# Two multi-head attention layers and a LoRA-adapted feed-forward layer

A Trainium2 kernel in raw Bass, and a series of changes to it. Each change is traced through the code, then its result is given.

Each attention layer works through 16 groups of four heads, whose query and key rows sit in one of three slots of SBUF. For a later group the tensor engine computes score pieces into three rotating banks of `ps_m`, and the vector engine reduces each to row maxima; the pool engine splits the negated maxima into two parts, which are turned by a matmul and sent by DMA into the query rows as a shift. For the current group, `scores` fills `ps_s`, the scalar engine writes exponentials to `p_sb`, and `values` accumulates numerators and denominators in `ps_o`. Semaphore counts order the engines: `piece_ready` and `piece_taken` for `ps_m`, `score_ready` and `exp_done` for `ps_s`, `pv_done` and `out_copied` for `p_sb` and `ps_o`. The tensor engine interleaves pieces that are needed later, mostly those of later groups, with the units of the current one.

## The inputs

The reference program's inputs, by name, type and shape:

~~~text
L0_attn_a_hidden_states: float32 [2, 1024, 512]
L0_attn_a_Wq: float32 [512, 512]
L0_attn_a_Wc: float32 [512, 64]
L0_attn_a_Wk: float32 [64, 512]
L0_attn_a_Wv: float32 [64, 512]
L0_attn_a_Wo: float32 [512, 512]
L0_attn_b_w_attn: float32 [512, 1536]
L0_attn_b_b_attn: float32 [1536]
L0_attn_b_w_proj: float32 [512, 512]
L0_attn_b_b_proj: float32 [512]
L0_ffn_lora_A: float32 [8, 16, 512]
L0_ffn_lora_B: float32 [8, 512, 16]
L0_ffn_W: float32 [512, 512]
L0_ffn_bias: float32 [512]
L0_ffn_lora_weights: float32 [8]
~~~

## The kernel

This version passes the check below. Parts that the changes do not touch are left out, as marked.

~~~python
from contextlib import ExitStack
import numpy as np
import concourse.bass as bass
from concourse import mybir
ALU = mybir.AluOpType
ACT = mybir.ActivationFunctionType
AX = mybir.AxisListType
BF16 = mybir.dt.bfloat16
F32 = mybir.dt.float32
F32R = mybir.dt.float32r
P = 128
B, S, D = 2, 1024, 512
H, DH = 32, 16
LATENT = 64
RANKS = 128
T = B * S
TILES = T // P
CHUNK = 512
NC = T // CHUNK
TPC = CHUNK // P
KC = D // P
GH = 4
GPB = H // GH
NG = B * GPB
GD = GH * DH
VW = 32
EPS = 1e-5
LORA_SCALE = 2.0
NEG = -1e30
LOWEST = -3e38
BANKS = 8
Q_PARTS = (0, 0, 1)
K_PARTS = (0, 1, 0)
SROWS = DH * len(Q_PARTS)
SHIFT_ROWS = 2
ALIBI_ROWS = 2
PAIR = 2
ROW_TILE = P // PAIR
SLOTS = 3
def wait_past(e, sem, value):
    if value > 0:
        e.wait_ge(sem, value)
class Slot:
    QK_WORDS = 2 * (GH // PAIR) * S
    V_WORDS = 8 * GH * VW
# ... lines 46 to 53 left out
    def load_q_row(self, e, r, tile, q_d, g, loaded):
        row = ROW_TILE * tile + DH * r
        heads = q_d[Q_PARTS[r], bass.ds(g * 2 * GD, 2 * GD), :].rearrange("(n e d) t -> e d n t", e=PAIR, d=DH)
        e.dma_start(self.q[row:row + DH, :, :, :].rearrange("d a n t -> d (a n) t").bitcast(F32),
                    heads[tile]).then_inc(loaded, 16)
    def load_k_row(self, e, r, tile, k_d, g, loaded):
        row = ROW_TILE * tile + DH * r
        heads = k_d[K_PARTS[r], bass.ds(g * GD, GD), :].rearrange("(n e d) t -> e d n t", e=PAIR, d=DH)
        e.dma_start(self.k[row:row + DH, :, :].bitcast(F32), heads[tile]).then_inc(loaded, 16)
    def load_q(self, e, q_d, g, loaded):
        for r in range(len(Q_PARTS)):
            for tile in range(PAIR):
                self.load_q_row(e, r, tile, q_d, g, loaded)
    def load_alibi(self, e, alibi_d, g, loaded):
        for tile in range(PAIR):
            row = ROW_TILE * tile + SROWS
            e.dma_start(self.k[row:row + self.al, :, :].bitcast(F32),
                        alibi_d[bass.ds((g * PAIR + tile) * self.al, self.al), :].rearrange("w (n t) -> w n t", t=S)
                        ).then_inc(loaded, 16)
    def load_k(self, e, k_d, g, alibi_d, loaded):
        for r in range(len(K_PARTS)):
            for tile in range(PAIR):
                self.load_k_row(e, r, tile, k_d, g, loaded)
        if self.al:
            self.load_alibi(e, alibi_d, g, loaded)
    def load_v(self, e, v_d, g, loaded):
        e.dma_start(self.v[:, :, :], v_d[bass.ds(g * P, P), :].rearrange("p (k c) -> p k c", k=8)
                    ).then_inc(loaded, 16)
    def set_rows(self, e, ones_d, done):
        ones = ones_d[:, :].rearrange("w (n t) -> w n t", t=S)
        for tile in range(PAIR):
            row = ROW_TILE * tile
            e.dma_start(self.k[row + self.crow:row + self.rows, :, :].bitcast(F32), ones).then_inc(done, 16)
            if self.al:
                e.dma_start(self.q[row + SROWS:row + self.crow, :, :, :].rearrange("w a n t -> w (a n t)").bitcast(F32),
                            ones_d[:, :]).then_inc(done, 16)
    def count_loads(self, nc, ctx, name):
        self.all_loaded = ctx.enter_context(nc.semaphore(f"{name}_loaded"))
    def load_share(self, e, i, q_d, k_d, v_d, alibi_d, ones_d):
        rows = len(Q_PARTS) * PAIR
        if i < rows:
            r, tile = divmod(i, PAIR)
            self.load_q_row(e, r, tile, q_d, 0, self.all_loaded)
            self.load_k_row(e, r, tile, k_d, 0, self.all_loaded)
        elif i == rows:
            self.load_v(e, v_d, 0, self.all_loaded)
        else:
            self.set_rows(e, ones_d, self.all_loaded)
            if self.al:
                self.load_alibi(e, alibi_d, 0, self.all_loaded)
    def wait_loaded(self, e):
        own_rows = PAIR * (3 if self.al else 1)
        e.wait_ge(self.all_loaded, 16 * (PAIR * (len(Q_PARTS) + len(K_PARTS)) + 1 + own_rows))
def attention(nc, tag, causal, scale, consts, q_d, k_d, v_d, o_d, z_d, alibi_d, ones_d, first, more, output, late, to_split):
    units = [(qh, kt) for qh in range(2) for kt in range((4 * (qh + 1)) if causal else 8)]
    NU = len(units)
    pieces = []
    for qh in range(2):
        for pair in range(GH // PAIR):
            for qt in range(4 * qh, 4 * qh + 4):
                for half in range(2):
                    n = min(CHUNK, P * (qt + 1) - CHUNK * half) if causal else CHUNK
                    if n > 0:
                        pieces += [(pair, e, qt, half, n) for e in range(PAIR)]
    NPC = len(pieces)
    PPU = NPC // NU
    NPH = PPU * sum(qh == 0 for qh, _ in units)
    AHEAD = PPU * (13 if causal else 11)
    columns = [CHUNK - (max(0, P * kt - CHUNK * qh) if causal else 0) for qh, kt in units]
    before_unit = [2 * round(NPC * sum(columns[:u]) / sum(columns) / 2) for u in range(NU + 1)]
    crow, rows = first.crow, first.rows
    ROWS_H = GH * 4
    TURNED = SHIFT_ROWS * ROWS_H
    TPU = 2
    NT = NU * TPU
    NP = 4
    MXB = 3
    K_LOAD = 16 * PAIR * (len(K_PARTS) + (1 if causal else 0))
    LOAD = 16 * PAIR * len(Q_PARTS) + K_LOAD
    SETS = 16 * (SLOTS - 1) * PAIR * (2 if causal else 1)
    SHIFT = 16 * PAIR
    ITEMS = NPC + 2
    first_of = {qh: min(u for u in range(NU) if units[u][0] == qh) for qh in range(2)}
    last_of = {qh: max(u for u in range(NU) if units[u][0] == qh) for qh in range(2)}
    def item(g, i):
        if g == 0 and i < PPU:
            return i
        return g * ITEMS + (i - 1 if i < PPU else i if i < NPH + PPU else i + 1)
    def turned_item(g, qh):
        if qh == 0:
            return g * ITEMS + (NPH + PPU)
        if g == NG - 1:
            return NG * ITEMS - 1
        return g * ITEMS + (ITEMS - 1 + PPU)
    def bank_of(g, i):
        return item(g, i) % MXB
    def turned_bank(g, qh):
        return turned_item(g, qh) % MXB
    with ExitStack() as ctx:
        def sb(name, shape, dt):
            return ctx.enter_context(nc.sbuf_tensor(f"{tag}_{name}", shape, dt))
        def sem(name):
            return ctx.enter_context(nc.semaphore(f"{tag}_{name}"))
# ... lines 157 to 171 left out
        ps_s = ctx.enter_context(nc.psum_tensor(f"{tag}_ps_s", [P, 4, CHUNK], F32))
        ps_m = ctx.enter_context(nc.psum_tensor(f"{tag}_ps_m", [P, MXB, CHUNK], F32))
        ps_o = ctx.enter_context(nc.psum_tensor(f"{tag}_ps_o", [P, CHUNK], F32))
# ... lines 175 to 190 left out
        shift_loaded = sem("shift_loaded")
        score_ready = sem("score_ready")
        exp_done = sem("exp_done")
        if causal:
            masks_loaded = sem("masks_loaded")
        pv_done = sem("pv_done")
        out_copied = sem("out_copied")
        block = ctx.enter_context(nc.Block())
        @block.gpsimd
        def _(pool):
            pool.memset(zeros[:, :], 0.0).then_inc(zeroed, 1)
            pool.wait_ge(zeroed, 1)
            slots[1].load_k(pool, k_d, 1, alibi_d, first_loaded[0])
            def split(columns):
                return columns.rearrange("p (e n) -> p e n", e=PAIR)
            def parts_of_maxima(g, qh):
                pool.wait_ge(negated, g * 2 + (qh + 1))
                if (g, qh) != (0, 0):
                    before = turned_item(g, 0) if qh else turned_item(g - 1, 1)
                    pool.wait_ge(piece_taken, before + 1)
                pool.tensor_tensor(cparts[:, :, 0, :], split(negm[:, :]), split(zeros[:, :]),
                                   ALU.subtract).then_inc(high_ready, 1)
                pool.wait_ge(high_ready, g * 2 + (qh + 1))
                pool.tensor_tensor(cparts[:, :, 1, :], split(negm[:, :]), cparts[:, :, 0, :].bitcast(F32),
                                   ALU.subtract).then_inc(parts_ready, 1)
            for qh in range(2):
                parts_of_maxima(0, qh)
            slots[2].load_k(pool, k_d, 2, alibi_d, first_loaded[1])
            for to, source in late:
                pool.dma_start(to, source).then_inc(late_loaded, 16)
            for g in range(1, NG):
                for qh in range(2):
                    parts_of_maxima(g, qh)
            pool.wait_ge(late_loaded, 16 * len(late))
            for n, (whole, high, low_part) in enumerate(to_split):
                pool.wait_ge(w_high_ready, n + 1)
                pool.tensor_tensor(low_part[:, :, :], whole[:, :, :], high[:, :, :].bitcast(F32),
                                   ALU.subtract).then_inc(w_split, 1)
            if to_split:
                pool.wait_ge(w_split, len(to_split))
        @block.sync
        def _(sp):
            def load(g, j):
                slots[j].load_q(sp, q_d, g, qk_loaded[j])
                slots[j].load_k(sp, k_d, g, alibi_d, qk_loaded[j])
                slots[j].load_v(sp, v_d, g, v_loaded[j])
            def shift_rows(g, j, qh):
                sp.wait_ge(piece_taken, turned_item(g, qh) + 1)
                for tile in range(PAIR):
                    row, n = ROW_TILE * tile + crow, TURNED // PAIR
                    sp.dma_start(slots[j].q[row:row + SHIFT_ROWS, qh, :, :].rearrange("w n t -> w (n t)").rearrange(
                                     "w (n t) -> w n t", t=P).bitcast(F32),
                                 cturned[tile * n:(tile + 1) * n, :]).then_inc(shift_loaded, 16)
            def store(s, qh):
                sp.wait_ge(out_copied, 2 * s + qh + 1)
                sp.dma_start(z_d[qh, bass.ds(s * GH, GH), :], o_sb[DH:P:VW, qh, :]).then_inc(out_stored[qh], 16)
                half = slice(qh * CHUNK, (qh + 1) * CHUNK)
                for h in range(GH):
                    sp.dma_start(o_d[bass.ds(s * GD + h * DH, DH), half],
                                 o_sb[VW * h:VW * h + DH, qh, :]).then_inc(out_stored[qh], 16)
            def step(s, j, ahead=True, loads=True):
                shift_rows(s, j, 1)
                if s == NG - 2:
                    for qh in range(2):
                        sp.wait_ge(out_stored[qh], output.STORES * s)
                    output.load_denominators(sp, 0)
                if s == NG - 1:
                    output.store_reciprocals(sp, 0)
                    output.load(sp, 0)
                if loads:
                    sp.wait_ge(pv_done, s * NU)
                    load(s + (SLOTS - 1), (j + SLOTS - 1) % SLOTS)
                store(s, 0)
                if ahead:
                    shift_rows(s + 1, (j + 1) % SLOTS, 0)
                store(s, 1)
            if causal:
                sp.dma_start(masks[:, :], consts["masks_d"]).then_inc(masks_loaded, 16)
            for g in range(1, SLOTS):
                slots[g].set_rows(sp, ones_d, rows_set)
            for g in range(1, SLOTS):
                slots[g].load_q(sp, q_d, g, qk_loaded[g])
                slots[g].load_v(sp, v_d, g, v_loaded[g])
            shift_rows(0, 0, 0)
            for s in range(NG):
                step(s, s % SLOTS, ahead=s + 1 < NG, loads=0 < s < NG - SLOTS + 1)
        @block.tensor
        def _(pe):
            def loads(g):
                return g // SLOTS + (1 if g % SLOTS else 0)
            def add_mask(to, mask, row):
                tile = slice(row, row + ROW_TILE)
                for half in range(2):
                    pe.matmul(to[:, half * ROW_TILE:(half + 1) * ROW_TILE], mask[tile, half, :], half_ident[tile, :],
                              start=(half == 0), stop=False, skip_group_check=True)
            def maxima(g, j, i):
                pair, e, qt, half, keys = pieces[i]
                if i == 0:
                    if causal and g == 0:
                        pe.wait_ge(masks_loaded, 16)
                    if j:
                        pe.wait_ge(rows_set, SETS)
                        pe.wait_ge(first_loaded[j - 1], K_LOAD)
                    wait_past(pe, qk_loaded[j], loads(g) * LOAD - (K_LOAD if j else 0))
                if e == 0:
                    wait_past(pe, piece_taken, item(g, i + 1) + (1 - MXB))
                row = ROW_TILE * e
                q = slots[j].q[row:row + crow, qt // 4, pair, qt % 4 * P:(qt % 4 + 1) * P]
                k = slots[j].k[row:row + crow, pair, half * CHUNK:half * CHUNK + keys]
                diagonal = causal and half == qt // 4
                if diagonal:
                    add_mask(ps_m[:, bank_of(g, i), keys - P:keys], mask_of_query, row)
                pe.matmul(ps_m[:, bank_of(g, i), 0:keys], q, k, start=not diagonal, stop=True,
                          skip_group_check=diagonal).then_inc(piece_ready, 1)
            def turn_maxima(g, qh):
                pe.wait_ge(parts_ready, g * 2 + (qh + 1))
                pe.wait_ge(piece_taken, turned_item(g, qh) + (1 - MXB))
                pe.matmul(ps_m[0:TURNED, turned_bank(g, qh), 0:P],
                          cparts[:, :, :, :].rearrange("p e w n -> p (e w n)").bitcast(F32),
                          consts["ident"][:, :], start=True, stop=True).then_inc(piece_ready, 1)
            def ahead(s, j, lo, hi):
                for x in range(lo, hi):
                    past, i = divmod(x, NPC)
                    g, slot = s + past, (j + past) % SLOTS
                    if g < NG:
                        maxima(g, slot, i)
                    if i == PPU - 1 and 0 < g <= NG:
                        turn_maxima(g - 1, 1)
                    if i == NPH + PPU - 1 and g < NG:
                        turn_maxima(g, 0)
            def scores(s, j, u, pair):
                qh, kt = units[u]
                off = max(0, P * kt - CHUNK * qh) if causal else 0
                diagonal = causal and P * kt >= CHUNK * qh
                if u == first_of[qh] and pair == 0:
                    pe.wait_ge(shift_loaded, s * (2 * SHIFT) + SHIFT * (qh + 1))
                wait_past(pe, exp_done, s * NT + (2 * u + pair - 1))
                for e in range(PAIR):
                    row = ROW_TILE * e
                    k = slots[j].k[row:row + rows, pair, kt * P:(kt + 1) * P]
                    q = slots[j].q[row:row + rows, qh, pair, off:CHUNK]
                    if diagonal:
                        add_mask(ps_s[:, PAIR * pair + e, off:off + P], mask_of_key, row)
                    mm = pe.matmul(ps_s[:, PAIR * pair + e, off:CHUNK], k, q, start=not diagonal, stop=True,
                                   skip_group_check=diagonal)
                mm.then_inc(score_ready, 1)
            def values(s, j, u):
                qh, kt = units[u]
                off = max(0, P * kt - CHUNK * qh) if causal else 0
                pe.wait_ge(exp_done, s * NT + (2 * u + 2))
                if u == 0:
                    wait_past(pe, v_loaded[j], loads(s) * 16)
                if u == first_of[qh]:
                    wait_past(pe, out_copied, 2 * s + qh)
                for h in range(GH):
                    mm = pe.matmul(ps_o[VW * h:VW * (h + 1), off:CHUNK], slots[j].v[:, kt, VW * h:VW * (h + 1)],
                                   p_sb[:, (2 * u + h // 2) % NP, h % 2, off:CHUNK],
                                   start=(u == first_of[qh]), stop=(u == last_of[qh]))
                mm.then_inc(pv_done, 1)
            def step(s, j):
                for u in range(NU):
                    lo, hi = AHEAD + before_unit[u], AHEAD + before_unit[u + 1]
                    cut = lo + PAIR * ((hi - lo + PAIR) // (2 * PAIR))
                    scores(s, j, u, 0)
                    ahead(s, j, lo, cut)
                    scores(s, j, u, 1)
                    if u:
                        values(s, j, u - 1)
                    ahead(s, j, cut, hi)
                values(s, j, NU - 1)
            ahead(0, 0, 0, AHEAD)
            for s in range(NG):
                step(s, s % SLOTS)
        @block.scalar
        def _(act):
            def copy_out(s, qh):
                act.wait_ge(pv_done, s * NU + (last_of[qh] + 1))
                wait_past(act, out_stored[qh], s * output.STORES)
                act.activation(o_sb[:, qh, :], ps_o[:, :], ACT.Copy).then_inc(out_copied, 1)
            def step(s):
                for u, (qh, kt) in enumerate(units):
                    off = max(0, P * kt - CHUNK * qh) if causal else 0
                    wait_past(act, pv_done, s * NU + (u - 1))
                    for pair in range(2):
                        act.wait_ge(score_ready, s * NT + (2 * u + pair + 1))
                        act.activation(p_sb[:, (2 * u + pair) % NP, :, off:CHUNK],
                                       ps_s[:, 2 * pair:2 * pair + 2, off:CHUNK], ACT.Exp,
                                       scale=scale).then_inc(exp_done, 1)
                    if u == last_of[0] + 1:
                        copy_out(s, 0)
                copy_out(s, 1)
            for s in range(NG):
                step(s)
                if s == NG - 3 and to_split:
                    act.wait_ge(late_loaded, 16 * len(late))
                    for whole, high, _ in to_split:
                        act.activation(high[:, :, :], whole[:, :, :], ACT.Copy).then_inc(w_high_ready, 1)
        @block.vector
        def _(dve):
            def reduce_piece(g, i):
                pair, e, qt, half, keys = pieces[i]
                at = e * (ROWS_H // PAIR) + pair * 4 + qt % 4
                to, from_ = mxp[:, qt // 4, at, half:half + 1], ps_m[:, bank_of(g, i), 0:keys]
                dve.wait_ge(piece_ready, item(g, i) + 1)
                dve.tensor_reduce(to, from_, AX.X, ALU.max).then_inc(piece_taken, 1)
            def negated_maxima(g, qh):
                dve.wait_ge(piece_taken, item(g, (NPH, NPC)[qh] - 1) + 1)
                wait_past(dve, parts_ready, g * 2 + qh)
                dve.tensor_reduce(negm[:, :], mxp[:, qh, :, :], AX.X, ALU.max, negate=True).then_inc(negated, 1)
            def copy_turned(g, qh):
                dve.wait_ge(piece_ready, turned_item(g, qh) + 1)
                wait_past(dve, shift_loaded, g * (2 * SHIFT) + SHIFT * qh)
                dve.tensor_copy(cturned[:, :], ps_m[0:TURNED, turned_bank(g, qh), 0:P]).then_inc(piece_taken, 1)
            def ahead(s, lo, hi):
                for x in range(lo, hi):
                    past, i = divmod(x, NPC)
                    g = s + past
                    if g < NG:
                        reduce_piece(g, i)
                    if i == PPU - 1 and 0 < g <= NG:
                        copy_turned(g - 1, 1)
                    if g < NG:
                        if i == NPH + PPU - 1:
                            copy_turned(g, 0)
                        if i + 1 in (NPH, NPC):
                            negated_maxima(g, int(i + 1 == NPC))
# ... lines 417 to 424 left out
def bank_plan(tasks):
    return {task: (n % BANKS, n // BANKS) for n, task in enumerate(tasks)}
class Banks:
    def __init__(self, nc, ctx, tag, tasks):
        self.place = bank_plan(tasks)
        self.done = 0
        assert len(self.place) == len(tasks)
        self.ps = ctx.enter_context(nc.psum_tensor(f"{tag}_ps", [P, BANKS, CHUNK], F32))
        self.filled = ctx.enter_context(nc.semaphore(f"{tag}_filled"))
        self.drained = [ctx.enter_context(nc.semaphore(f"{tag}_drained{b}")) for b in range(BANKS)]
    def out(self, task):
        return self.ps[:, self.place[task][0], :]
    def wait_empty(self, pe, task):
        bank, before = self.place[task]
        if before:
            pe.wait_ge(self.drained[bank], before)
    def wait_full(self, e, task):
        bank, before = self.place[task]
        e.wait_ge(self.filled, before * BANKS + bank + 1)
    def wait_drained(self, e, task):
        bank, before = self.place[task]
        e.wait_ge(self.drained[bank], before + 1)
    def fill(self, task):
        bank, before = self.place[task]
        assert before * BANKS + bank == self.done, task
        self.done += 1
        return self.filled
    def drain(self, task):
        return self.drained[self.place[task][0]]
PARTS = 4
# ... lines 455 to 465 left out
def stored_counts(uses):
    return 16 * (uses + uses // 2)
def wait_first_batch(sp, parts_stored, v_stored):
    for i in range(PARTS):
        sp.wait_ge(parts_stored[i], stored_counts(2 * 2 * KC // PARTS))
    for i in range(2):
        sp.wait_ge(v_stored[i], 16 * TPC)
def split_products(pe, out, lhs, rhs, pieces):
    steps = [(kc, a, b) for kc in range(pieces) for a, b in ((0, 0), (0, 1), (1, 0))]
    for n, (kc, a, b) in enumerate(steps):
        mm = pe.matmul(out, lhs[a](kc), rhs[b](kc), start=(n == 0), stop=(n == len(steps) - 1))
    return mm
class Norm:
    def __init__(self, nc, ctx, tag, x_sb, consts):
        def sb(name, shape):
            return ctx.enter_context(nc.sbuf_tensor(f"{tag}_{name}", shape, F32))
        def sem(name):
            return ctx.enter_context(nc.semaphore(f"{tag}_{name}"))
# ... lines 484 to 494 left out
    def vector(self, dve, nth, c, turned=None):
        base = nth * 2 * TPC
        for t in range(TPC):
            dve.bn_stats(self.stats[:, t, :], self.x_sb[:, c * TPC + t, :]).then_inc(self.steps, 1)
        for t in range(TPC):
            dve.wait_ge(self.steps, base + t + 1)
# ... lines 501 to 509 left out
    def gpsimd(self, pool, nth):
        pool.wait_ge(self.var_ready, nth + 1)
        pool.tensor_tensor(self.rstd[:, :], self.var[:, :], self.minus_half[:, 0:TPC],
                           ALU.pow).then_inc(self.rstd_ready, 1)
    def transposes(self, pe, banks, nth, tasks, ident):
        for kc, task in enumerate(tasks):
            banks.wait_empty(pe, task)
            for t in range(TPC):
                if kc == 0:
                    pe.wait_ge(self.xn_ready, nth * TPC + t + 1)
                mm = pe.transpose(banks.out(task)[:, t * P:(t + 1) * P],
                                  self.xn[:, t, kc * P:(kc + 1) * P], ident[:, :])
            mm.then_inc(banks.fill(task), 1)
def project_a(nc, env, first):
    x_sb, w, consts = env["x_sb"], env["w"], env["consts"]
# ... lines 525 to 535 left out
    MIX = 3
    CONSTS = 16 * 2
    PT = 2 * KC
    def plain(i):
        return (w_raw if i < KC else plain_q)[:, i % KC, :]
    def plain_task(c, i):
        return ("k", c, i) if i < KC else ("q", c, i - KC)
    w_raw = w["proj"]
    with ExitStack() as ctx:
        def sb(name, shape, dt=F32):
            return ctx.enter_context(nc.sbuf_tensor(f"pa_{name}", shape, dt))
        def sem(name):
            return ctx.enter_context(nc.semaphore(f"pa_{name}"))
# ... lines 549 to 585 left out
        def _(sp):
            for name in ("ident", "minus_half"):
                sp.dma_start(consts[name][:, :], env["ins"][name]).then_inc(consts_loaded, 16)
            for c in range(NC):
                sp.dma_start(x_sb[:, c * TPC:(c + 1) * TPC, :],
# ... lines 591 to 615 left out
            for c in range(NC):
                b, half = c // 2, c % 2
                def store_v():
                    for t in range(TPC):
                        n = c * TPC + t
                        banks.wait_drained(sp, ("v", c, t))
                        sp.dma_start(
                            env["va_d"].rearrange("(g p) (k c) -> p g k c", p=P, k=8)[
                                :, b * GPB:(b + 1) * GPB, half * TPC + t, :],
                            vt[:, n % 2, :, :].rearrange("p (g h) c -> p g (h c)", h=GH)).then_inc(v_stored[n % 2], 16)
                store_v()
                for i in range(PT):
# ... lines 628 to 631 left out
                    if c == 2:
                        if i == 0:
                            wait_first_batch(sp, parts_stored, v_stored)
                            sp.wait_ge(late_loaded, 16 * (len(late) + 1))
                        first.load_share(sp, i, env["qa_d"], env["ka_d"], env["va_d"], None, env["ones"])
                    if c == 0 and i == 0:
                        for dst, src in late:
                            sp.dma_start(dst, src).then_inc(late_loaded, 16)
                        sp.dma_start(w["bqk"][:, :], env["b_attn"][0:2 * D].rearrange("(m p) -> p m", p=P),
                                     allow_slow_non_contiguous=True).then_inc(late_loaded, 16)
            for i in range(PARTS):
                sp.wait_ge(parts_stored[i], stored_counts(NC * PT // PARTS))
            for i in range(2):
                sp.wait_ge(v_stored[i], 16 * (NC * TPC // 2))
            sp.wait_ge(late_loaded, 16 * (len(late) + 1))
            first.wait_loaded(sp)
        @block.tensor
        def _(pe):
# ... lines 650 to 652 left out
            for ot in range(KC):
                mm = pe.transpose(banks.out("loraB")[:, ot * P:(ot + 1) * P], lora_b[:, ot, :], ident[:, :])
            mm.then_inc(banks.fill("loraB"), 1)
            banks.wait_drained(pe, "loraB")
            pe.wait_ge(w_loaded, 16)
            for kc in range(KC):
# ... lines 659 to 662 left out
                mm = pe.matmul(out, lora_a[:, kc * P:(kc + 1) * P], lora_bt[:, :], start=False, stop=True,
                               skip_group_check=True)
                mm.then_inc(banks.fill(("fold", kc)), 1)
            norm.transposes(pe, banks, 0, turn_tasks[0], ident)
            pe.wait_ge(attn_loaded, 64)
            pe.wait_ge(w_split, 2)
            pe.wait_ge(table_loaded, 48)
            for c in range(NC):
                def rotated(i):
                    task = ("rotated", c, i)
                    banks.wait_empty(pe, task)
                    banks.wait_drained(pe, plain_task(c, i))
                    pe.matmul(banks.out(task), rot[:, :], plain(i),
                              start=True, stop=True).then_inc(banks.fill(task), 1)
                x_parts = [lambda kc: xnt[:, c % 2, kc, :], lambda kc: xnt_low[:, c % 2, kc, :]]
                def query(m):
# ... lines 679 to 691 left out
                for m in range(KC):
                    task = ("k", c, m)
                    banks.wait_empty(pe, task)
                    pe.matmul(banks.out(task), w["k"][:, m * P:(m + 1) * P], latent[:, c % 2, :],
                              start=True, stop=True).then_inc(banks.fill(task), 1)
                for t in range(TPC):
                    task = ("v", c, t)
                    banks.wait_empty(pe, task)
                    pe.matmul(banks.out(task), latent[:, c % 2, t * P:(t + 1) * P], w["v"][:, :],
                              start=True, stop=True).then_inc(banks.fill(task), 1)
                for i in range(KC):
                    rotated(i)
# ... lines 704 to 713 left out
        def _(act):
            def copy(dst, task):
                banks.wait_full(act, task)
                act.activation(dst, banks.out(task), ACT.Copy).then_inc(banks.drain(task), 1)
            def copy_plain(c, i):
                if c:
                    act.wait_ge(roped_ready, (c - 1) * PT + i + 1)
                copy(plain(i), plain_task(c, i))
            def high(c, i):
                n = c * PT + i
                if n >= PARTS:
                    act.wait_ge(parts_stored[n % PARTS], stored_counts(n // PARTS))
                act.wait_ge(roped_ready, n + 1)
                act.activation(parts[:, n % PARTS, 0, :], roped[:, n % MIX, :], ACT.Copy).then_inc(high_ready, 1)
            def turned(c, pieces):
                if c < NC:
                    for kc in pieces:
                        banks.wait_full(act, turn_tasks[c][kc])
                        act.activation(xnt[:, c % 2, kc, :], banks.out(turn_tasks[c][kc]),
                                       ACT.Copy).then_inc(x_high_ready, 1)
# ... lines 734 to 736 left out
            def chunk_begun(c):
                banks.wait_full(act, ("latent", c))
                act.activation(latent[:, c % 2, :], banks.out(("latent", c))[0:LATENT, :],
                               ACT.Copy).then_inc(banks.drain(("latent", c)), 1)
                copy_plain(c, KC)
# ... lines 742 to 813 left out
            def low(n):
                dve.wait_ge(high_ready, n + 1)
                dve.tensor_tensor(parts[:, n % PARTS, 1, :], roped[:, n % MIX, :],
                                  parts[:, n % PARTS, 0, :].bitcast(F32), ALU.subtract).then_inc(low_ready, 1)
            def normalise(c):
                dve.wait_ge(x_loaded[c], 16)
                norm.vector(dve, c, c, c and (lambda: banks.wait_full(dve, turn_tasks[c - 1][-1])))
            def turned_low(c):
                for kc, task in enumerate(turn_tasks[c]):
                    dve.wait_ge(x_high_ready, c * KC + kc + 1)
                    dve.tensor_tensor(xnt_low[:, c % 2, kc, :], banks.out(task), xnt[:, c % 2, kc, :].bitcast(F32),
                                      ALU.subtract).then_inc(banks.drain(task), 1)
# ... lines 826 to 843 left out
class Output:
    def __init__(self, nc, ctx, tag, o_d, z_d, rz_d, o_memory=None):
        def sb(name, shape):
            return ctx.enter_context(nc.sbuf_tensor(f"{tag}_{name}", shape, F32))
        def sem(name):
            return ctx.enter_context(nc.semaphore(f"{tag}_{name}"))
# ... lines 850 to 862 left out
    STORES = 16 * (GH + 1)
    @staticmethod
    def heads_of(t, c):
        return t[c % 2, (c // 2) * H:(c // 2 + 1) * H, :].rearrange("h (a t) -> (h a) t", t=P)
    def load_denominators(self, sp, b):
        for c in (2 * b, 2 * b + 1):
            sp.dma_start(self.z_sb[:, c, :], self.heads_of(self.z_d, c)).then_inc(self.z_loaded, 16)
    def reciprocals(self, dve, b):
        dve.wait_ge(self.z_loaded, 32 * (b + 1))
        for c in (2 * b, 2 * b + 1):
            dve.reciprocal(self.rz_sb[:, c, :], self.z_sb[:, c, :]).then_inc(self.rz_ready, 1)
    def store_reciprocals(self, sp, b):
        for c in (2 * b, 2 * b + 1):
            sp.wait_ge(self.rz_ready, c + 1)
            sp.dma_start(self.heads_of(self.rz_d, c), self.rz_sb[:, c, :]).then_inc(self.rz_stored, 16)
# ... lines 878 to 889 left out
    def scale(self, dve, c):
        dve.wait_ge(self.o_loaded[c % 2], 16 * (KC + 1) * (c // 2 + 1))
        for kc in range(KC):
            dve.tensor_tensor(self.o_sb[:, c % 2, kc, :], self.o_sb[:, c % 2, kc, :], self.rzt[:, kc, :],
                              ALU.mult).then_inc(self.o_scaled, 1)
def output_and_ffn(nc, env, tag, output, w_out, out_bias, nxt, w_eff, first=None):
    x_sb, w, consts = env["x_sb"], env["w"], env["consts"]
    fast = len(w_out) > 1
    STEPS = NC + (2 if nxt else 1)
    MIX, PT = 3, 2 * KC
# ... lines 900 to 913 left out
    with ExitStack() as ctx:
        def sb(name, shape, dt=F32):
            return ctx.enter_context(nc.sbuf_tensor(f"{tag}_{name}", shape, dt))
        def sem(name):
            return ctx.enter_context(nc.semaphore(f"{tag}_{name}"))
# ... lines 919 to 954 left out
        def bias_of(i):
            return w["bqk"][:, (i + KC) % PT:(i + KC) % PT + 1]
        block = ctx.enter_context(nc.Block())
        @block.sync
        def _(sp):
# ... lines 960 to 967 left out
            for k in range(STEPS):
# ... lines 969 to 972 left out
                if not nxt and 0 <= c < NC:
                    for t in range(TPC):
                        sp.wait_ge(added, f_added[c] - TPC + t + 1)
                        row = (c * TPC + t) * P
                        sp.dma_start(env["out"][row:row + P, :], x_sb[:, c * TPC + t, :]).then_inc(out_stored, 16)
                c = k - 2
                if nxt and 0 <= c < NC:
# ... lines 980 to 990 left out
                    for t in range(TPC):
                        n = c * TPC + t
                        banks.wait_drained(sp, ("v", c, t))
                        sp.dma_start(
                            env["vb_d"].rearrange("(g p) (k c) -> p g k c", p=P, k=8)[
                                :, b * GPB:(b + 1) * GPB, half * TPC + t, :],
                            vt[:, n % 2, :, :].rearrange("p (g h) c -> p g (h c)", h=GH)).then_inc(v_stored[n % 2], 16)
            if nxt:
                first.wait_loaded(sp)
# ... lines 1000 to 1006 left out
        def _(pe):
            ident = consts["ident"]
            def natural(kind, c, lhs, weights, cols=slice(0, D)):
                for t in range(TPC):
# ... lines 1011 to 1016 left out
                    else:
                        for kc in range(KC):
                            mm = pe.matmul(banks.out(task), lhs[0][:, kc, tokens], weights[0][:, kc, cols],
                                           start=(kc == 0), stop=(kc == KC - 1))
                    mm.then_inc(banks.fill(task), 1)
            for k in range(STEPS):
                if 0 <= k - 1 < NC:
                    f_norm.transposes(pe, banks, k - 1, f_turns[k - 1], ident)
                if k < NC:
                    pe.wait_ge(o_split if fast else output.o_scaled, KC * (k + 1))
                    natural("o", k, o_parts if fast else [output.o_sb[:, k % 2]], w_out)
                if nxt and 0 <= k - 2 < NC:
# ... lines 1029 to 1048 left out
        def _(act):
            def turned(xnt, tasks):
                for kc, task in enumerate(tasks):
                    banks.wait_full(act, task)
                    act.activation(xnt[0][:, kc, :], banks.out(task),
                                   ACT.Copy).then_inc(turned_high if len(xnt) > 1 else banks.drain(task), 1)
            def high(c, i):
                n = c * PT + i
# ... lines 1057 to 1108 left out
            def low(c, i):
                n, task = c * PT + i, ("qk", c, i)
                dve.wait_ge(high_ready, n + 1)
                dve.scalar_tensor_tensor(out=parts[:, n % PARTS, 1, :], in0=banks.out(task), scalar=bias_of(i),
                                         in1=parts[:, n % PARTS, 0, :].bitcast(F32), op0=ALU.add,
                                         op1=ALU.subtract).then_inc(banks.drain(task), 1)
# ... lines 1115 to 1122 left out
            def turned_low(xnt, nth, tasks):
                for kc, task in enumerate(tasks):
                    dve.wait_ge(turned_high, nth * KC + kc + 1)
                    dve.tensor_tensor(xnt[1][:, kc, :], banks.out(task), xnt[0][:, kc, :].bitcast(F32),
                                      ALU.subtract).then_inc(banks.drain(task), 1)
            def output_low(k):
                for kc in range(KC):
                    dve.wait_ge(o_high_ready, KC * k + kc + 1)
                    dve.tensor_tensor(o_parts[1][:, kc, :], output.o_sb[:, k % 2, kc, :],
                                      o_parts[0][:, kc, :].bitcast(F32), ALU.subtract).then_inc(o_split, 1)
# ... lines 1133 to 1167 left out
def build(nc, ins, out):
    env = {
# ... lines 1170 to 1175 left out
        "lora_A": ins["L0_ffn_lora_A"], "lora_B": ins["L0_ffn_lora_B"], "W": ins["L0_ffn_W"],
        "bias": ins["L0_ffn_bias"], "lora_weights": ins["L0_ffn_lora_weights"],
        "cos": ins["cos"], "sin": ins["sin"], "rot": ins["rot"], "ins": ins,
        "ones": nc.dram_tensor("ones_rows", [SHIFT_ROWS, GH // PAIR * S], F32).ap(),
        "alibi": nc.dram_tensor("alibi_rows", [NG * PAIR * ALIBI_ROWS, GH // PAIR * S], F32).ap(),
    }
    for a in "ab":
        env[f"q{a}_d"] = nc.dram_tensor(f"q{a}_parts", [2, 2 * B * D, CHUNK], F32).ap()
        env[f"k{a}_d"] = nc.dram_tensor(f"k{a}_parts", [2, B * D, S], F32).ap()
        env[f"v{a}_d"] = nc.dram_tensor(f"v{a}_groups", [NG * P, 8 * GH * VW], F32).ap()
        env[f"o{a}_d"] = nc.dram_tensor(f"o{a}_sums", [B * D, S], F32).ap()
        env[f"z{a}_d"] = nc.dram_tensor(f"z{a}_sums", [2, B * H, CHUNK], F32).ap()
        env[f"rz{a}_d"] = nc.dram_tensor(f"z{a}_reciprocals", [2, B * H, CHUNK], F32).ap()
    with ExitStack() as ctx:
        def sb(name, shape, dt=F32):
            return ctx.enter_context(nc.sbuf_tensor(name, shape, dt))
        env["x_sb"] = sb("x_sb", [P, TILES, D])
        env["w"] = {
            "o": sb("w_o", [P, KC, D]), "eff": sb("w_eff", [P, KC, D]),
            "proj": sb("w_proj", [P, KC, D]), "bqk": sb("b_qk", [P, 2 * KC]), "bv": sb("b_v", [P, D]),
            "bias": sb("b_ffn", [P, D]), "bproj": sb("b_proj", [P, D]),
        }
        consts = env["consts"] = {
            "ident": sb("ident", [P, P]), "minus_half": sb("minus_half", [P, 8]),
            "masks_d": ins["masks"],
        }
        def also(name, memory_at, words):
            return nc.alloc_sbuf_tensor_at(name, [P, words], F32R, offset=memory_at)
        def at_here():
            return (nc.sbuf_base + 31) // 32 * 32
        slot_at = at_here()
        env["slot_memory"] = sb("slot_memory", [P, Slot.QK_WORDS + Slot.V_WORDS])
        slot_v = env["slot_memory"][:, Slot.QK_WORDS:]
        o_at = at_here()
        env["o_memory"] = sb("o_memory", [P, Slot.QK_WORDS])
        v_memory = sb("v_memory", [P, Slot.V_WORDS])
        slot_qk = also("slot_qk", slot_at, Slot.QK_WORDS)
        first = Slot(slot_qk, slot_v, False)
        second_b = Slot(slot_qk, slot_v, True)
        first_b = Slot(also("o_qk", o_at, Slot.QK_WORDS), v_memory[:, :], True)
        first.count_loads(nc, ctx, "first_a")
        first_b.count_loads(nc, ctx, "first_b")
        with ExitStack() as early:
            w = env["w"]
            for name, shape in (("q", [P, KC, D]), ("c", [P, KC, LATENT]), ("k", [LATENT, D]), ("v", [LATENT, D])):
                w[name] = early.enter_context(nc.sbuf_tensor(f"w_{name}", shape, F32))
# ... lines 1222 to 1228 left out
        with ExitStack() as both:
            output = Output(nc, both, "out_b", env["ob_d"], env["zb_d"], env["rzb_d"])
            split = {name: [both.enter_context(nc.sbuf_tensor(f"w_{name}_{part}", [P, KC, D], F32R))
# ... lines 1232 to 1237 left out
def in_parts(x):
    bits = x.view(np.uint32)
    high = ((bits + np.uint32(0x7FF) + ((bits >> np.uint32(12)) & np.uint32(1))) & np.uint32(0xFFFFF000)).view(np.float32)
    return high, (x - high).astype(np.float32)
def shape_constants():
# ... lines 1243 to 1260 left out
    return {
        "cos": np.tile(np.cos(angle), (P // DH, 1)).astype(np.float32),
        "sin": np.tile(np.sin(angle), (P // DH, 1)).astype(np.float32),
# ... lines 1264 to 1270 left out
NAMES = ["L0_attn_a_hidden_states", "L0_attn_a_Wq", "L0_attn_a_Wc", "L0_attn_a_Wk", "L0_attn_a_Wv",
         "L0_attn_a_Wo", "L0_attn_b_w_attn", "L0_attn_b_b_attn", "L0_attn_b_w_proj", "L0_attn_b_b_proj",
         "L0_ffn_lora_A", "L0_ffn_lora_B", "L0_ffn_W", "L0_ffn_bias", "L0_ffn_lora_weights"]
def kernel(**inputs):
# ... lines 1275 to 1280 left out
    for name, a in host.items():
        arrays[f"in_{name}"] = a
        ins[name] = nc.dram_tensor(f"in_{name}", a.shape, mybir.dt.from_np(a.dtype), kind="ExternalInput").ap()
    out = nc.dram_tensor("out", (B, S, D), F32, kind="ExternalOutput").ap()
# ... lines 1285 to 1288 left out
~~~

## The check

Each version is built for the chip and then run in the instruction-level simulator with its race detector on. The run must end, and the outputs must be finite and agree with the reference within bounds. A version can fail by a data race (a PSUM bank conflict among them), a semaphore race, a deadlock, NaN or inf, wrong values, a read of memory that it has not written, or a refusal by the build. The simulator fills memory that was never written with NaN and refuses most reads of bytes that still belong to an earlier tile.

## Change 1, to the kernel above

~~~diff
--- before.py
+++ after.py
@@ -297,11 +297,7 @@
                 row = ROW_TILE * e
                 q = slots[j].q[row:row + crow, qt // 4, pair, qt % 4 * P:(qt % 4 + 1) * P]
                 k = slots[j].k[row:row + crow, pair, half * CHUNK:half * CHUNK + keys]
-                diagonal = causal and half == qt // 4
-                if diagonal:
-                    add_mask(ps_m[:, bank_of(g, i), keys - P:keys], mask_of_query, row)
-                pe.matmul(ps_m[:, bank_of(g, i), 0:keys], q, k, start=not diagonal, stop=True,
-                          skip_group_check=diagonal).then_inc(piece_ready, 1)
+                pe.matmul(ps_m[:, bank_of(g, i), 0:keys], q, k, start=True, stop=True).then_inc(piece_ready, 1)
             def turn_maxima(g, qh):
                 pe.wait_ge(parts_ready, g * 2 + (qh + 1))
                 pe.wait_ge(piece_taken, turned_item(g, qh) + (1 - MXB))
@@ -321,7 +317,6 @@
             def scores(s, j, u, pair):
                 qh, kt = units[u]
                 off = max(0, P * kt - CHUNK * qh) if causal else 0
-                diagonal = causal and P * kt >= CHUNK * qh
                 if u == first_of[qh] and pair == 0:
                     pe.wait_ge(shift_loaded, s * (2 * SHIFT) + SHIFT * (qh + 1))
                 wait_past(pe, exp_done, s * NT + (2 * u + pair - 1))
@@ -329,10 +324,7 @@
                     row = ROW_TILE * e
                     k = slots[j].k[row:row + rows, pair, kt * P:(kt + 1) * P]
                     q = slots[j].q[row:row + rows, qh, pair, off:CHUNK]
-                    if diagonal:
-                        add_mask(ps_s[:, PAIR * pair + e, off:off + P], mask_of_key, row)
-                    mm = pe.matmul(ps_s[:, PAIR * pair + e, off:CHUNK], k, q, start=not diagonal, stop=True,
-                                   skip_group_check=diagonal)
+                    mm = pe.matmul(ps_s[:, PAIR * pair + e, off:CHUNK], k, q, start=True, stop=True)
                 mm.then_inc(score_ready, 1)
             def values(s, j, u):
                 qh, kt = units[u]
~~~

The change removes the `add_mask` matmuls from `maxima` and `scores`, so that each product there is one matmul with `start=True`. Two things are to be checked: whether every entry of `p_sb` that `values` reads for a key after its query is zero in the causal case, and whether the row maxima in `mxp` are a suitable shift for the keys each query may attend to.

`scores` now fills columns `off:CHUNK` of a `ps_s` bank with one product of `k` and `q`. The scalar engine applies `ACT.Exp` with `scale` to those columns, and `values` multiplies the resulting `p_sb` into `ps_o`. For `qh` 0 and `kt` 0, `off` is 0, so columns 0 to 127 hold keys 0 to 127 against queries 0 to 127, both triangles of the block. `off` skips only whole blocks of 128 queries. In each of the eight diagonal blocks of a head, later keys therefore keep positive weights: query 0 sums keys 0 to 127 where it may attend to key 0 alone.

On the diagonal `keys` is `P * (qt + 1) - CHUNK * half`, so `reduce_piece` takes its maximum over up to 127 later keys too. This still bounds every score that is summed, and a shift common to a query cancels between its numerators and the denominator that `store` sends to `z_d`. The shift keeps the outputs finite, but both sums contain forbidden keys, so the causal layer gives wrong values, most of all for early queries.

Verdict: it gives wrong values.

Result: the version gave wrong values.

~~~text
output 0 (2, 1024, 512): relative error 3.876e-01 (under 2e-2 is asked for); farthest at (1, 4, 57): 16.665502548217773 for -26.543373107910156
~~~

## Change 2, to the kernel above

~~~diff
--- before.py
+++ after.py
@@ -292,8 +292,7 @@
                         pe.wait_ge(rows_set, SETS)
                         pe.wait_ge(first_loaded[j - 1], K_LOAD)
                     wait_past(pe, qk_loaded[j], loads(g) * LOAD - (K_LOAD if j else 0))
-                if e == 0:
-                    wait_past(pe, piece_taken, item(g, i + 1) + (1 - MXB))
+                wait_past(pe, piece_taken, item(g, i) + (1 - MXB))
                 row = ROW_TILE * e
                 q = slots[j].q[row:row + crow, qt // 4, pair, qt % 4 * P:(qt % 4 + 1) * P]
                 k = slots[j].k[row:row + crow, pair, half * CHUNK:half * CHUNK + keys]
~~~

The change makes every matmul in `maxima` wait on `piece_taken` for its own item, where one wait at `e == 0` served both pieces of a pair. Two things are to be checked: whether that count means the earlier contents of bank `bank_of(g, i)` of `ps_m` have been read, and whether `item` and `turned_item` number the pieces in the order in which both engines handle them.

`MXB` is 3, so the piece with item n waits until `piece_taken` reaches n - 2. `bank_of` is n % 3, and that bank was last filled for item n - 3. `reduce_piece` and `copy_turned` attach the increment to the instruction that reads `ps_m`. The Trainium skill's page "PSUM — Partial Sum Buffer" states that VectorE's queue is strict FIFO and that such an increment fires on completion. A count of n - 2 therefore means that items 0 to n - 3 have been read, for either `e`.

Both `ahead` functions walk `x` upward and handle the piece first, then the turned item after `i == PPU - 1` or `i == NPH + PPU - 1`. In the causal case group 0 has items 0 to 19, `turned_item(0, 0)` is 20, and pieces 20 to 47 have items 21 to 48. Group 1 goes on with 49 to 52, `turned_item(0, 1)` is 53, and the next piece is 54. Without a mask the same run reads 0 to 35, 36, 37 to 64, 65 to 68, 69, 70. The numbers have no gap, and every wait names items issued earlier. The first piece of a pair now asks for one item less than before and the second for the count that its pair already asked for, so no new circle arises.

Verdict: it passes the check.

Result: the version passed the check.

## Change 3, to the kernel above

~~~diff
--- before.py
+++ after.py
@@ -114,7 +114,7 @@
                 for half in range(2):
                     n = min(CHUNK, P * (qt + 1) - CHUNK * half) if causal else CHUNK
                     if n > 0:
-                        pieces += [(pair, e, qt, half, n) for e in range(PAIR)]
+                        pieces += [(pair, e, qt, half, n) for e in reversed(range(PAIR))]
     NPC = len(pieces)
     PPU = NPC // NU
     NPH = PPU * sum(qh == 0 for qh, _ in units)
@@ -213,14 +213,15 @@
                 pool.wait_ge(high_ready, g * 2 + (qh + 1))
                 pool.tensor_tensor(cparts[:, :, 1, :], split(negm[:, :]), cparts[:, :, 0, :].bitcast(F32),
                                    ALU.subtract).then_inc(parts_ready, 1)
-            for qh in range(2):
-                parts_of_maxima(0, qh)
+            parts_of_maxima(0, 0)
             slots[2].load_k(pool, k_d, 2, alibi_d, first_loaded[1])
-            for to, source in late:
-                pool.dma_start(to, source).then_inc(late_loaded, 16)
+            parts_of_maxima(0, 1)
             for g in range(1, NG):
                 for qh in range(2):
                     parts_of_maxima(g, qh)
+                if g == 2:
+                    for to, source in late:
+                        pool.dma_start(to, source).then_inc(late_loaded, 16)
             pool.wait_ge(late_loaded, 16 * len(late))
             for n, (whole, high, low_part) in enumerate(to_split):
                 pool.wait_ge(w_high_ready, n + 1)
@@ -318,47 +319,63 @@
                         turn_maxima(g - 1, 1)
                     if i == NPH + PPU - 1 and g < NG:
                         turn_maxima(g, 0)
-            def scores(s, j, u, pair):
+            def scores(s, j, u, pair, e):
                 qh, kt = units[u]
                 off = max(0, P * kt - CHUNK * qh) if causal else 0
                 diagonal = causal and P * kt >= CHUNK * qh
-                if u == first_of[qh] and pair == 0:
+                if u == first_of[qh] and pair == 0 and e == 0:
                     pe.wait_ge(shift_loaded, s * (2 * SHIFT) + SHIFT * (qh + 1))
-                wait_past(pe, exp_done, s * NT + (2 * u + pair - 1))
-                for e in range(PAIR):
-                    row = ROW_TILE * e
-                    k = slots[j].k[row:row + rows, pair, kt * P:(kt + 1) * P]
-                    q = slots[j].q[row:row + rows, qh, pair, off:CHUNK]
-                    if diagonal:
-                        add_mask(ps_s[:, PAIR * pair + e, off:off + P], mask_of_key, row)
-                    mm = pe.matmul(ps_s[:, PAIR * pair + e, off:CHUNK], k, q, start=not diagonal, stop=True,
-                                   skip_group_check=diagonal)
-                mm.then_inc(score_ready, 1)
-            def values(s, j, u):
+                if e == 0:
+                    wait_past(pe, exp_done, s * NT + (2 * u + pair - 1))
+                row = ROW_TILE * e
+                k = slots[j].k[row:row + rows, pair, kt * P:(kt + 1) * P]
+                q = slots[j].q[row:row + rows, qh, pair, off:CHUNK]
+                if diagonal:
+                    add_mask(ps_s[:, PAIR * pair + e, off:off + P], mask_of_key, row)
+                mm = pe.matmul(ps_s[:, PAIR * pair + e, off:CHUNK], k, q, start=not diagonal, stop=True,
+                               skip_group_check=diagonal)
+                if e == PAIR - 1:
+                    mm.then_inc(score_ready, 1)
+            def values(s, j, u, part):
                 qh, kt = units[u]
                 off = max(0, P * kt - CHUNK * qh) if causal else 0
+                lo, hi = max(off, part * CHUNK // 2), (part + 1) * CHUNK // 2
                 pe.wait_ge(exp_done, s * NT + (2 * u + 2))
-                if u == 0:
+                if u == 0 and part == 0:
                     wait_past(pe, v_loaded[j], loads(s) * 16)
-                if u == first_of[qh]:
+                if u == first_of[qh] and part == 0:
                     wait_past(pe, out_copied, 2 * s + qh)
-                for h in range(GH):
-                    mm = pe.matmul(ps_o[VW * h:VW * (h + 1), off:CHUNK], slots[j].v[:, kt, VW * h:VW * (h + 1)],
-                                   p_sb[:, (2 * u + h // 2) % NP, h % 2, off:CHUNK],
-                                   start=(u == first_of[qh]), stop=(u == last_of[qh]))
-                mm.then_inc(pv_done, 1)
+                for h in range(GH if lo < hi else 0):
+                    mm = pe.matmul(ps_o[VW * h:VW * (h + 1), lo:hi], slots[j].v[:, kt, VW * h:VW * (h + 1)],
+                                   p_sb[:, (2 * u + h // 2) % NP, h % 2, lo:hi],
+                                   start=(u == first_of[qh] and part == 0), stop=(u == last_of[qh] and part == 1))
+                if part:
+                    mm.then_inc(pv_done, 1)
+            def half_unit(s, j, u, pair, lo, hi):
+                scores(s, j, u, pair, 0)
+                ahead(s, j, lo, min(lo + 1, hi))
+                scores(s, j, u, pair, 1)
+                ahead(s, j, min(lo + 1, hi), hi)
             def step(s, j):
                 for u in range(NU):
                     lo, hi = AHEAD + before_unit[u], AHEAD + before_unit[u + 1]
                     cut = lo + PAIR * ((hi - lo + PAIR) // (2 * PAIR))
-                    scores(s, j, u, 0)
-                    ahead(s, j, lo, cut)
-                    scores(s, j, u, 1)
+                    half_unit(s, j, u, 0, lo, cut)
                     if u:
-                        values(s, j, u - 1)
-                    ahead(s, j, cut, hi)
-                values(s, j, NU - 1)
-            ahead(0, 0, 0, AHEAD)
+                        values(s, j, u - 1, 0)
+                    half_unit(s, j, u, 1, cut, hi)
+                    if u:
+                        values(s, j, u - 1, 1)
+                values(s, j, NU - 1, 0)
+                values(s, j, NU - 1, 1)
+            def keep_clock(columns):
+                x = consts["x"]
+                pe.matmul(ps_s[:, 2 * PAIR - 1, 0:columns], x[:, 0:P], x[:, 0:columns], start=True, stop=True)
+            for _ in range(4):
+                keep_clock(CHUNK)
+            for i in range(0, AHEAD, PAIR):
+                ahead(0, 0, i, min(i + PAIR, AHEAD))
+                keep_clock(CHUNK // 2)
             for s in range(NG):
                 step(s, s % SLOTS)
         @block.scalar
@@ -1197,7 +1214,7 @@
         }
         consts = env["consts"] = {
             "ident": sb("ident", [P, P]), "minus_half": sb("minus_half", [P, 8]),
-            "masks_d": ins["masks"],
+            "masks_d": ins["masks"], "x": env["x_sb"][:, 0, :],
         }
         def also(name, memory_at, words):
             return nc.alloc_sbuf_tensor_at(name, [P, words], F32R, offset=memory_at)
~~~

The change reverses `e` within each pair of pieces, splits `scores` and `values` into parts, adds `keep_clock` matmuls and moves loads on the pool queue. Two things are to be checked: whether every `maxima` matmul follows a `piece_taken` wait that covers its own bank of `ps_m`, and whether the upper columns of `ps_o`, written without `start`, begin each sum by overwriting.

With `e` descending, the wait for `item(g, i + 1) + (1 - MXB)` stands before the second piece of a pair. For a pair with items n and n + 1 followed by n + 2, it asks for a count of n, so items 0 to n - 1 have been read. Item n + 1 reuses the bank of n - 2, and the next pair's first piece, n + 2, that of n - 1: both are covered. Around `turned_item(0, 0)`, which is 20, piece 19 waits for 21 - 2 = 19, and item 21 reuses the bank of 18. At a group's end `item(0, 48)` and `item(1, 0)` are both 49.

`ps_o` is 2 KiB per partition, one bank, and head `h` writes one quadrant of 32 partitions. The first unit of each `qh` has `off` 0, so its part 0 writes columns 0 to 255 with `start`. The Trainium skill's page "PSUM — Partial Sum Buffer" states that this clears the written-bits of the whole bank on that quadrant. Part 1 is the next write there and overwrites columns 256 to 511; later units add. Part 1 is never empty, so `pv_done` counts once per unit. The `keep_clock` matmuls write bank 3 of `ps_s` before any `scores` matmul, on the same engine, and `slots[2].load_k` and the `late` loads are still issued once each, behind parts that do not need them.

Verdict: it passes the check.

Result: the version passed the check.

## Change 4, on top of change 3

~~~diff
--- before.py
+++ after.py
@@ -213,15 +213,14 @@
                 pool.wait_ge(high_ready, g * 2 + (qh + 1))
                 pool.tensor_tensor(cparts[:, :, 1, :], split(negm[:, :]), cparts[:, :, 0, :].bitcast(F32),
                                    ALU.subtract).then_inc(parts_ready, 1)
-            parts_of_maxima(0, 0)
+            for qh in range(2):
+                parts_of_maxima(0, qh)
             slots[2].load_k(pool, k_d, 2, alibi_d, first_loaded[1])
-            parts_of_maxima(0, 1)
+            for to, source in late:
+                pool.dma_start(to, source).then_inc(late_loaded, 16)
             for g in range(1, NG):
                 for qh in range(2):
                     parts_of_maxima(g, qh)
-                if g == 2:
-                    for to, source in late:
-                        pool.dma_start(to, source).then_inc(late_loaded, 16)
             pool.wait_ge(late_loaded, 16 * len(late))
             for n, (whole, high, low_part) in enumerate(to_split):
                 pool.wait_ge(w_high_ready, n + 1)
@@ -293,8 +292,7 @@
                         pe.wait_ge(rows_set, SETS)
                         pe.wait_ge(first_loaded[j - 1], K_LOAD)
                     wait_past(pe, qk_loaded[j], loads(g) * LOAD - (K_LOAD if j else 0))
-                if e == 0:
-                    wait_past(pe, piece_taken, item(g, i + 1) + (1 - MXB))
+                wait_past(pe, piece_taken, item(g, i) + (1 - MXB))
                 row = ROW_TILE * e
                 q = slots[j].q[row:row + crow, qt // 4, pair, qt % 4 * P:(qt % 4 + 1) * P]
                 k = slots[j].k[row:row + crow, pair, half * CHUNK:half * CHUNK + keys]
~~~

The change makes each `maxima` matmul wait on `piece_taken` for its own item, and issues the `slots[2]` and `late` loads after both `parts_of_maxima(0, qh)` calls. Two things are to be checked: whether each wait covers the last read of bank `bank_of(g, i)` with `e` reversed, and whether the pool's order leaves no circular wait among `negated`, `parts_ready` and `first_loaded`.

In a reversed pair the piece with `e` 1 has item n and the piece with `e` 0 has n + 1. Their waits ask for `piece_taken` of n - 2 and n - 1, so items up to n - 3 and n - 2 have been read. Banks are item numbers modulo 3, so those are exactly the previous users of the two banks; `e` does not enter the count.

`parts_of_maxima(0, 1)` waits for `negated` 2 and for `turned_item(0, 0)` to be taken. Both need group 0's pieces, which use slot 0 and wait on no `first_loaded`, and `turn_maxima(0, 0)`, whose `parts_ready` count of 1 comes from the call before. `turn_maxima(0, 1)` stands at `x` = `NPC` + 3, behind four pieces of group 1, which wait on `first_loaded[0]`; that load is issued ahead of both calls. Only the groups of slot 2 wait on `first_loaded[1]`, the earliest being group 2. The pool queue thus reaches `slots[2].load_k` without needing it, then issues each `late` load once, which matches `16 * len(late)`.

Verdict: it passes the check.

Result: the version passed the check.

## Change 5, on top of change 3

~~~diff
--- before.py
+++ after.py
@@ -293,8 +293,7 @@
                         pe.wait_ge(rows_set, SETS)
                         pe.wait_ge(first_loaded[j - 1], K_LOAD)
                     wait_past(pe, qk_loaded[j], loads(g) * LOAD - (K_LOAD if j else 0))
-                if e == 0:
-                    wait_past(pe, piece_taken, item(g, i + 1) + (1 - MXB))
+                wait_past(pe, piece_taken, item(g, i) + (1 - MXB))
                 row = ROW_TILE * e
                 q = slots[j].q[row:row + crow, qt // 4, pair, qt % 4 * P:(qt % 4 + 1) * P]
                 k = slots[j].k[row:row + crow, pair, half * CHUNK:half * CHUNK + keys]
~~~

The change replaces the `piece_taken` wait at `e == 0`, which counted to the next item, with a wait before every `maxima` matmul that counts to its own. Two things are to be checked: whether both pieces of a reversed pair find their `ps_m` bank already read, and whether the count stays right where a `turned_item` or a new group falls between two pieces.

Each piece now waits for `piece_taken` to reach its own item number minus 2. A reversed pair holds items n and n + 1, and their banks last held items n - 3 and n - 2. Counts of n - 2 and n - 1 say that the vector engine, a strict FIFO, has finished reading everything up to those. The first piece of a pair, which had no wait of its own in the version it starts from, is now covered directly.

In the causal case piece 19 of group 0 has item 19, `turned_item(0, 0)` is 20 and piece 20 has item 21. That piece waits for 19, which covers item 18, the last user of bank 0, while `turn_maxima` waits for 18 and covers item 17 in bank 2. At the group's end piece 47 has item 48 and `item(1, 0)` is 49, which waits for 47 and covers item 46 in bank 1. Then `item(1, 3)` is 52, `turned_item(0, 1)` 53 and `item(1, 4)` 54, which covers item 51. All these counts belong to matmuls issued earlier, and the version it starts from asked for at least as much by the same point, so every wait can be met.

Verdict: it passes the check.

Result: the version passed the check.

## Change 6, on top of change 5

~~~diff
--- before.py
+++ after.py
@@ -114,7 +114,7 @@
                 for half in range(2):
                     n = min(CHUNK, P * (qt + 1) - CHUNK * half) if causal else CHUNK
                     if n > 0:
-                        pieces += [(pair, e, qt, half, n) for e in reversed(range(PAIR))]
+                        pieces += [(pair, e, qt, half, n) for e in range(PAIR)]
     NPC = len(pieces)
     PPU = NPC // NU
     NPH = PPU * sum(qh == 0 for qh, _ in units)
~~~

The change lists the two pieces of each pair with `e` ascending instead of descending and leaves the wait before every `maxima` matmul as it is. Two things are to be checked: whether the `piece_taken` wait protects each bank of `ps_m` whichever `e` comes first, and whether `reduce_piece` puts each maximum in the column of `mxp` that belongs to its `e`.

The wait before each matmul is `item(g, i) + (1 - MXB)`, and `item` depends on the group and the position `i` alone. Item n goes to bank n % 3 and waits for `piece_taken` of n - 2, which means items 0 to n - 3 have been reduced or copied, including the bank's last user n - 3. Swapping the two tuples of a pair changes which `row` a matmul reads, not its item, bank or count. The slot waits hang on `i == 0`, so they too precede whichever `e` comes first.

`maxima` and `reduce_piece` both unpack `pieces[i]`, with the same `i` that gives the bank, so the vector engine pairs each bank with the `e` that filled it. Its column is `e * (ROWS_H // PAIR) + pair * 4 + qt % 4`; with `ROWS_H` 16, `e` 0 takes columns 0 to 7 and `e` 1 columns 8 to 15. `split` separates them as `(e n)`, and `shift_rows` sends turned rows 0 to 15 and 16 to 31 to row tiles 0 and 1. `negated_maxima` waits for the last piece of each half by count, so both orders are complete there.

Verdict: it passes the check.

Result: the version passed the check.
